# A change to a kernel

A Trainium2 kernel in raw Bass. Each change is traced through the code before it is run; then its result is given, and at the end why.

## The inputs

From the reference program:

~~~python
kernel_name = 'mk_lm_tower_d1_tok_ids256_r4_ffdf00'
~~~

The reference program's inputs, by name, type and shape:

~~~text
x: int32 [2, 2048]
mask_BS_i0_1: int32 [2, 2048]
itok_BS_0_299: int32 [2, 2048]
L0_tok_skill_w: float32 [21]
L0_tok_skill_b: float32 [21]
L0_tok_att_w: float32 [21]
L0_tok_att_b: float32 [21]
L0_tok_mast_w: float32 [22]
L0_tok_mast_b: float32 [22]
L0_tok_proj_w: float32 [64, 64]
L0_tok_proj_b: float32 [64]
L0_attn_W_in: float32 [256, 64]
L0_attn_conv_w: float32 [128, 128]
L0_attn_conv_b: float32 [128]
L0_attn_x_proj_w: float32 [2, 48, 128]
L0_attn_dt_w: float32 [2, 128, 16]
L0_attn_dt_b: float32 [2, 128]
L0_attn_A_logs: float32 [256, 16]
L0_attn_Ds: float32 [256]
L0_attn_ln_w: float32 [128]
L0_attn_ln_b: float32 [128]
L0_attn_W_out: float32 [64, 128]
L0_ffn_route_id: int32 [64]
L0_ffn_Wi: float32 [128, 64]
L0_ffn_bi: float32 [128]
L0_ffn_Wr: float32 [2, 16, 128, 128]
L0_ffn_br: float32 [2, 16, 128]
L0_ffn_Ws: float32 [2, 1, 128, 128]
L0_ffn_bs: float32 [2, 1, 128]
L0_ffn_Wo: float32 [64, 128]
L0_ffn_bo: float32 [64]
~~~

## The kernel

This version passes the check below. Parts that the changes do not touch are left out, as marked.

~~~python
from contextlib import ExitStack
import concourse.bass as bass
from concourse import mybir
F32 = mybir.dt.float32
BF16 = mybir.dt.bfloat16
I32 = mybir.dt.int32
U16 = mybir.dt.uint16
ALU = mybir.AluOpType
ACT = mybir.ActivationFunctionType
AX = mybir.AxisListType
ds = bass.ds
B, L = 2, 2048
NSK = 75
E = 64
DI = 128
K = 2
N = 16
R = 16
HID = 128
NX = 16
NL = 2
NR = 64
TG = B * L // NR
T = B * L
NC = T // 128
CB = L // 128
HC = 512
CQ = L // HC
NSEG = B * K * CQ
TB = HC // 128
PG = 32
NP = N // 2
NA = 2
CN = 4
CB_ = N // CN
NCR = 3
NPV = 3
NH = N // 2
NF = 4
FR = 3 * 3 * NF
BR = 96
EPS = 1e-5
XMAX = 39.0
Q = T // HC
# ... lines 45 to 57 stand in the diff
    k = r // CQ
    return b, k, b * CQ + (r if k == 0 else K * CQ - 1 - r)
def bursts(s):
    if s == 0:
        return {1: (0, 3), 3: (1, 0), 6: (1, 1), 9: (1, 2), 13: (1, 3)}
    return {n: (s + 1, i) for i, n in enumerate((0, 4, 8, 13))} if s + 1 < NSEG else {}
def copies(s):
    if s == 0:
        at = {(0, 2): (0, 0, 0, 0), (0, 3): (2, 2, 2, 2), (1, 0): (4, 4, 5, 5), (1, 1): (7, 7, 8, 8),
              (1, 2): (10, 10, 11, 11), (1, 3): (14, 14, 15, 15)}
    elif s + 1 < NSEG:
        at = {(s + 1, i): (4 * i + 2, 4 * i + 2, 4 * i + 3, 4 * i + 3) for i in range(4)}
# ... lines 70 to 76 stand in the diff
            return ctx.enter_context(nc.sbuf_tensor(name, shape, dt))
        def sem(name):
            return ctx.enter_context(nc.semaphore(name))
        ps = ctx.enter_context(nc.psum_tensor("ps", [128, 8, 512], F32))
        cf = sb("cf", [128, CFW])
        cbf = sb("cbf", [128, CBW], BF16)
# ... lines 83 to 94 left out
        wi_ = sb("wi_", [128, HID])
        si = sb("si", [HID, NL, HID])
        wo_ = sb("wo_", [HID, 128])
        brh = sb("brh", [BR, NL * HID], BF16)
        brp = sb("brp", [BR, NL * HID], BF16)
        rtb = sb("rtb", [BR, NR], I32)
        ohr = sb("ohr", [BR, NR], BF16)
        rt = sb("rt", [1, NR], I32)
        rtw = sb("rtw", [1, 4, NR])
        slot = sb("slot", [1, NR], I32)
        dsum = sb("dsum", [DI, 1])
        eps = sb("eps", [128, 1])
# ... lines 107 to 114 stand in the diff
        val = sb("val", [128, 3, NC])
        ss = sb("ss", [128, 3, NC])
        gram = sb("gram", [128, NF * NF])
        wpair = sb("wpair", [E, NF, NF])
        w2 = sb("w2", [E, FR])
        gx = sb("gx", [DI, FR])
        GC = 3 * 128
        g36 = sb("g36", [FR, GC], BF16)
# ... lines 123 to 129 stand in the diff
        dut = sb("dut", [128, 2, TB, DI])
        bd = sb("bd", [128, TB, N, PG])
# ... lines 132 to 134 left out
        NBIG = 2 * N * HC + NPV * 2 * HC + NCR * CN * HC
        big = sb("big", [128, NBIG])
# ... lines 137 to 151 stand in the diff
        dw = big[0:R, 16768:17024].rearrange("p (k d) -> p k d", k=K)
        br = big[0:BR, 17024:17280]
        brr = big[0:BR, 17280:17536]
        rest = big[:, 17536:17792].rearrange("p (v f) -> p v f", v=2)
        sq, rs, tt, hn, fa, fb = (hb[:, 0, 3 + 2 * w:5 + 2 * w, :] for w in range(6))
# ... lines 157 to 176 stand in the diff
        xz_ready, xz_done = sem("xz_ready"), sem("xz_done")
        x_ready, x_min, x_exp, x_ln, x_delta, x_du = (sem(n) for n in (
            "dt_ready", "dt_clamped", "dt_exp", "dt_ln", "delta", "du"))
        dut_ready, dut_copied, bt_ready, d_built = (sem(n) for n in (
            "du_t", "du_t_copied", "b_t", "b_diag"))
        c_ready, c_copied, carried = sem("c_rows"), sem("c_rows_copied"), sem("carried")
        c_stored = [sem(f"c_stored{q}") for q in range(Q)]
        c_loaded = [sem(f"c_spread{r}") for r in range(NCR)]
        b_ready, b_copied, b_copied_v, a_ready, scan_done = (sem(n) for n in (
            "b_ready", "b_copied", "b_copied_vector", "a_ready", "scan_done"))
        p_done, sum_done, y_taken = (sem(n) for n in (
            "p_done", "sum_done", "y_taken"))
        q_sq, q_var, q_ln, q_rs, q_t1, q_t, q_o = (sem(n) for n in (
            "y_squared", "y_var", "y_ln", "y_rstd", "y_scaled", "y_gated", "o_ready"))
        q_sq2, q_var2, q_ln2, q_rs2, q_hn, q_w, q_f0, q_l0, q_f1, q_l1, q_f2, q_wo, q_out = (
# ... lines 192 to 197 stand in the diff
        def con(name, rows=128):
            a, b_ = CF[name]
            return cf[0:rows, a:b_]
# ... lines 201 to 203 left out
        def cb_view(ap):
            return ap.rearrange("p (b c) -> p c b", b=B)
# ... lines 206 to 215 left out
        def tokens(s):
            q = segment(s)[2]
            return slice(q * HC, (q + 1) * HC)
        def last(s):
            return HC - 1 if segment(s)[1] == 0 else 0
        def cbn(name, rows=128):
            a, b_ = CBF[name]
            return cbf[0:rows, a:b_]
# ... lines 224 to 235 stand in the diff
        dut_bank = [PB, YB] + [PB] * (NSEG - 2)
        bank_in, bank_var, bank_h1, bank_ffn = (0, 7), (1, 2), (3, 4), (5, 6)
# ... lines 238 to 240 left out
        def b_room(t, i, g):
            half = i // 2
            return hb[:, t % 2, half * NH:(half + 1) * NH, :].rearrange("p n (k t) -> p n k t", t=128)[
                :, :, 2 * (i % 2):2 * (i % 2) + 2, g * PG:(g + 1) * PG]
        block = ctx.enter_context(nc.Block())
# ... lines 246 to 267 stand in the diff
                    sp.wait_ge(c_copied, rows_copied(s))
                    sp.dma_start(crow[q], cst[:]).then_inc(c_stored[q], 16)
                    sp.wait_ge(c_stored[q], 16)
                for i in range(CB_):
                    blk = s * CB_ + i
                    opt_ge(sp, p_done, (blk - NCR + 1) * (CN // 2), blk >= NCR)
# ... lines 274 to 279 stand in the diff
                    experts(sp, 2 * qq + p + 2, p, 0)
                for p in range(2):
                    sp.wait_ge(q_out, 2 * qq + p + 1)
                    sp.dma_start(out[:, ds((2 * qq + p) * HC, HC)], z[0:E, ds((2 * qq + p) * HC, HC)]
                                 ).then_inc(out_stored, 16)
            for q in (Q - 2, Q - 1):
                sp.wait_ge(q_out, q + 1)
                sp.dma_start(out[:, q * HC:(q + 1) * HC], z[0:E, q * HC:(q + 1) * HC]).then_inc(out_stored, 16)
# ... lines 288 to 304 stand in the diff
                pool.tensor_tensor(du[:, s % 2, :], dl[:, s % 3, :], u[:, tokens(s)], ALU.mult).then_inc(x_du, 1)
            def pair(s, j):
                at = s * NP + j
                blk = s * CB_ + 2 * j // CN
                n = 2 * j % CN
                pool.wait_ge(c_loaded[blk % NCR], 16 * (blk // NCR + 1))
                opt_ge(pool, sum_done, 2 * (at - NPV + 1), at >= NPV)
                pool.wait_ge(scan_done, 2 * at + 2)
                pool.tensor_tensor(pv[:, at % NPV], hb[:, s % 2, 2 * j:2 * j + 2, :], cr[:, blk % NCR, n:n + 2, :],
                                   ALU.mult).then_inc(p_done, 1)
            gained(1)
            for s in range(NSEG):
                for j in range(NP):
# ... lines 318 to 323 stand in the diff
                    experts(pool, 2 * qq + p + 2, p, 1)
        @block.scalar
        def _(act):
# ... lines 327 to 337 stand in the diff
            act.wait_ge(set2, 1)
            act.activation(gx[:], ps[:, 7, GX], ACT.Copy).then_inc(set2_sb, 1)
            act.activation(gram[:], ps[:, 7, GRAM], ACT.Copy).then_inc(gram_sb, 1)
            act.wait_ge(s_late, 16 * 7)
            act.activation(na[:], al[:], ACT.Exp).then_inc(exp_a, 1)
            act.wait_ge(exp_a, 1)
            act.activation(na[:], na[:], ACT.Copy, scale=-1.0).then_inc(neg_a, 1)
            act.wait_ge(ss_ready, 4)
            act.activation(ss[:, 2, :], ss[:, 1, :], ACT.Ln).then_inc(rstd_ready, 1)
            act.wait_ge(rstd_ready, 1)
# ... lines 348 to 355 stand in the diff
                                   ).then_inc(xz_done, 1)
            act.preload_act_table_set("natural_log_exp_and_others")
# ... lines 358 to 362 left out
            def copy_c(s):
# ... lines 364 to 366 left out
                act.activation(cst[:], ps[0:K * N, c_bank[s], :], ACT.Copy).then_inc(c_copied, 1)
            def copy_dut(s):
                act.wait_ge(dut_ready, s + 1)
                opt_ge(act, b_ready, 4 * 4 * (s - 1), s > 1)
                act.activation(dut[:, s % 2].rearrange("p c d -> p (c d)"), ps[:, dut_bank[s], :], ACT.Copy
                               ).then_inc(dut_copied, 1)
            def copy_b(t, i, g):
# ... lines 374 to 377 left out
                act.activation(b_room(t, i, g), b_bank(g), ACT.Copy).then_inc(b_copied, 1)
            def carry_on(s, h):
                act.wait_ge(scan_done, s * N + NH * (h + 1))
                act.activation(carry[:, h * NH:(h + 1) * NH], hb[:, s % 2, h * NH:(h + 1) * NH, last(s + 1)], ACT.Copy
# ... lines 382 to 398 left out
            def early(n):
                for q in range(2):
                    step = n - 1 - q
                    if step == 0:
                        act.wait_ge(p_done, (NSEG - 1) * NP - 1)
                        act.wait_ge(carried, carries(NSEG - 1, 1))
# ... lines 405 to 429 left out
            act.wait_ge(neg_a, 1)
# ... lines 431 to 496 left out
            act.wait_ge(y_taken, taken(NSEG - 1))
# ... lines 498 to 513 left out
        @block.vector
        def _(dve):
# ... lines 516 to 586 stand in the diff
            dve.wait_ge(ss_ready, 1)
            dve.wait_ge(gram_sb, 1)
            dve.tensor_tensor(outg[:], outer[:], gram[:].unsqueeze(2).to_broadcast([128, NF * NF, NC]), ALU.mult
                              ).then_inc(ss_ready, 1)
            dve.wait_ge(ss_ready, 2)
            dve.tensor_reduce(ss[:, 0, :], outg[:].rearrange("p f c -> p c f"), AX.X, ALU.add).then_inc(ss_ready, 1)
            dve.wait_ge(ss_ready, 3)
            dve.tensor_scalar(ss[:, 1, :], ss[:, 0, :], 0.0, EPS, ALU.max, ALU.add).then_inc(ss_ready, 1)
            def in_parts(v, t0):
                fv = f2[:, v, :].rearrange("p (f c) -> p c f", f=NF)
                rv = rest[:, v, :].rearrange("p (f c) -> p c f", f=NF)
                def thrice(ap):
                    return ap.unsqueeze(2).to_broadcast([128, NC, 3, NF])
                dve.tensor_copy(parts[:, v, :, 0], thrice(fv)).then_inc(part_step, 1)
                dve.wait_ge(part_step, t0 + 1)
                dve.tensor_tensor(rv, fv, parts[:, v, :, 0, 0], ALU.subtract).then_inc(part_step, 1)
                dve.wait_ge(part_step, t0 + 2)
                dve.tensor_copy(parts[:, v, :, 1], thrice(rv)).then_inc(part_step, 1)
                dve.wait_ge(part_step, t0 + 3)
                dve.tensor_tensor(parts[:, v, :, 2], thrice(rv), parts[:, v, :, 1], ALU.subtract
                                  ).then_inc(part_step, 1)
            dve.wait_ge(rstd_ready, 2)
            dve.tensor_tensor(ftn, ft, ss[:, 0, :].unsqueeze(1).to_broadcast([128, NF, NC]), ALU.mult
                              ).then_inc(part_step, 1)
            dve.wait_ge(part_step, 1)
# ... lines 612 to 617 left out
            dve.wait_ge(s_late, 16 * 7)
            dve.tensor_tensor(dsum[:], chn("d0"), chn("d1"), ALU.add).then_inc(dsum_ready, 1)
            dve.wait_ge(dsum_ready, 1)
            dve.tensor_scalar(dcen[:], con("cen128"), dsum[:, 0:1], None, ALU.mult).then_inc(dcen_ready, 1)
            dve.tensor_reduce(pmean[:, 2:3], wou[:, 0:E], AX.X, ALU.add).then_inc(wou_step, 1)
            dve.wait_ge(wou_step, 1)
            dve.tensor_scalar(pmean[:, 3:4], pmean[:, 2:3], -1.0 / E, None, ALU.mult).then_inc(wou_step, 1)
            dve.wait_ge(wou_step, 2)
            dve.tensor_scalar(wou[:, E:2 * E], wou[:, 0:E], pmean[:, 3:4], None, ALU.add).then_inc(wou_step, 1)
            dve.tensor_copy(brh[:], br[:]).then_inc(bias_step, 1)
            dve.wait_ge(bias_step, 1)
            dve.scalar_tensor_tensor(brr[:], brh[:], con("mbr", BR)[:, 0:1], br[:], ALU.mult, ALU.add
                                     ).then_inc(bias_step, 1)
# ... lines 631 to 633 left out
            dve.scalar_tensor_tensor(brp[:], brh[:], con("mbr", BR)[:, 1:2], brr[:], ALU.mult, ALU.add
                                     ).then_inc(bias_step, 1)
            dve.tensor_scalar(ohr[:], rtb[:], con("eid", BR)[:, 0:1], con("eid", BR)[:, 1:2], ALU.is_equal, ALU.max
                              ).then_inc(bias_step, 1)
            dve.tensor_copy(rtw[:, 0, :], rt[:]).then_inc(route_step, 1)
            dve.wait_ge(route_step, 1)
            dve.tensor_scalar(rtw[:, 1, :], rtw[:, 0, :], 0.0, None, ALU.is_ge).then_inc(route_step, 1)
            dve.wait_ge(route_step, 2)
            dve.scalar_tensor_tensor(rtw[:, 2, :], rtw[:, 0, :], float(NX), rtw[:, 1, :], ALU.is_lt, ALU.mult
                                     ).then_inc(route_step, 1)
            dve.wait_ge(route_step, 3)
            dve.scalar_tensor_tensor(rtw[:, 3, :], rtw[:, 0, :], -float(NX), rtw[:, 2, :], ALU.add, ALU.mult
                                     ).then_inc(route_step, 1)
            dve.wait_ge(route_step, 4)
            dve.tensor_scalar(slot[:], rtw[:, 3, :], float(NX), None, ALU.add).then_inc(route_step, 1)
# ... lines 649 to 652 left out
            def clamped(s):
# ... lines 654 to 656 left out
                dve.tensor_scalar(xe[:], ps[:, dt_bank[s], :], chn(f"dt_b{k}"), XMAX,
                                  ALU.add, ALU.min).then_inc(x_min, 1)
            def delta(s):
                k = segment(s)[1]
                dve.wait_ge(x_ln, s + 1)
                dve.scalar_tensor_tensor(dl[:, s % 3, :], ps[:, dt_bank[s], :], chn(f"dt_b{k}"),
                                         xe[:], ALU.add, ALU.max).then_inc(x_delta, 1)
            def diagonal(s, i):
                dve.wait_ge(bt_ready, s + 1)
                opt_ge(dve, b_ready, 4 * (4 * (s - 1) + 3 + i // 2), s > 0)
                dve.tensor_tensor(bd[:, i], ps[:, SB_, i * N:(i + 1) * N].unsqueeze(2).to_broadcast([128, N, PG]),
                                  con("id32").unsqueeze(1).to_broadcast([128, N, PG]), ALU.mult).then_inc(d_built, 1)
# ... lines 669 to 671 left out
            def scan(s, n):
# ... lines 673 to 676 left out
                half = n // NH
                if n % NH == 0:
                    dve.wait_ge(b_copied, copied(s, 2 * half + 1, 4))
# ... lines 680 to 686 left out
            def early(n):
                for q in range(2):
                    step = n - 1 - q
                    if step == 4:
                        dve.wait_ge(q_rs, q + 1)
                        dve.scalar_tensor_tensor(tt[:, q, :], u[:, q * HC:(q + 1) * HC], chn("ln_w"), rs[:, q, :],
                                                 ALU.mult, ALU.mult).then_inc(q_t1, 1)
                    elif step == 5:
                        dve.wait_ge(q_t1, q + 1)
                        dve.scalar_tensor_tensor(tt[:, q, :], tt[:, q, :], chn("ln_b"), z[:, q * HC:(q + 1) * HC],
                                                 ALU.add, ALU.mult).then_inc(q_t, 1)
# ... lines 698 to 706 left out
            dve.tensor_tensor(du[:, 0, :], dl[:, 0, :], u[:, tokens(0)], ALU.mult).then_inc(x_du, 1)
# ... lines 708 to 732 left out
            def gated(qq):
                for p in range(2):
                    q = 2 * qq + p
                    dve.wait_ge(q_rs, q + 1)
                    dve.scalar_tensor_tensor(tt[:, p, :], u[:, ds(q * HC, HC)], chn("ln_w"), rs[:, p, :],
                                             ALU.mult, ALU.mult).then_inc(q_t1, 1)
                for p in range(2):
                    q = 2 * qq + p
                    dve.wait_ge(q_t1, q + 1)
                    dve.scalar_tensor_tensor(tt[:, p, :], tt[:, p, :], chn("ln_b"), z[:, ds(q * HC, HC)],
                                             ALU.add, ALU.mult).then_inc(q_t, 1)
            def normed(qq):
                for p in range(2):
                    dve.wait_ge(q_rs2, 2 * qq + p + 1)
                    dve.tensor_tensor(hn[E:128, p, :], ps[E:128, bank_h1[p], :], rs[E:128, p, :], ALU.mult
                                      ).then_inc(q_hn, 1)
            def result(qq):
                for p in range(2):
                    q = 2 * qq + p
                    h = z[0:E, ds(q * HC, HC)]
                    dve.wait_ge(q_wo, q + 1)
                    dve.scalar_tensor_tensor(h, ps[0:E, bank_ffn[p], :], chn("bo", E), h, ALU.add, ALU.add
# ... lines 755 to 757 left out
                normed(qq + 1)
                result(qq)
# ... lines 760 to 789 stand in the diff
            for k in range(K):
# ... lines 791 to 814 stand in the diff
                                     parts[:, v, 8 * c0 + i].rearrange("p i j f -> p (i j f)"), cbn("ident"))
# ... lines 816 to 822 stand in the diff
            for w in range(2):
                wt = g36[:, 128 + w * DI:128 + (w + 1) * DI]
                for i in range(Q):
# ... lines 826 to 830 left out
                    if w * Q + i in (3, 5, 7, 9):
                        c0 = (w * Q + i - 3) // 2
                        pe.wait_ge(part_step, 9)
# ... lines 834 to 874 left out
            def burst(t, i):
# ... lines 876 to 879 left out
                pe.wait_ge(dut_copied, t + 2 if i == 3 and 0 < t < NSEG - 1 else t + 1)
                pe.wait_ge(d_built, t * TB + 2 * (i % 2) + 2)
                ns = slice(i // 2 * NH, (i // 2 + 1) * NH)
                for k in range(2):
                    blk = 2 * (i % 2) + k
# ... lines 885 to 898 left out
            def add_up(s, j):
                at = s * NP + j
                pe.wait_ge(p_done, at + 1)
# ... lines 902 to 927 left out
            def early(n):
                for q in range(2):
                    step = n - 1 - q
                    if step == 1:
                        pe.wait_ge(q_sq, q + 1)
                        pe.matmul(ps[:, early_var[q], :], con("one128"), sq[:, q, :], start=True, stop=True
# ... lines 934 to 940 left out
                    elif step == 8:
                        pe.wait_ge(q_sq2, q + 1)
                        pe.matmul(ps[:, early_var[q], :], con("one64")[E:128, :], sq[E:128, q, :],
# ... lines 944 to 948 left out
            def layer(l, qq, p):
                q = 2 * qq + p
                src, ready, done = ((fa, q_f0, q_l0), (fb, q_f1, q_l1))[l]
                bank = bank_ffn[p]
# ... lines 953 to 960 stand in the diff
                for g in range(GQ):
                    m = pe.matmul(ps[:, bank, g * TG:(g + 1) * TG], we[:, p * GQ + g, l, :],
                                  src[:, p, g * TG:(g + 1) * TG], start=False, stop=(g == GQ - 1))
# ... lines 964 to 993 left out
            for s in range(NSEG):
                for n in range(N):
# ... lines 996 to 1003 left out
                    if n == 10 and s + 2 < NSEG:
                        b_t(s + 2)
                    if n == (9 if s == 0 else 8) and s + 2 < NSEG and segment(s + 2)[1] == 0:
# ... lines 1007 to 1009 left out
                    if n == 11 and s + 2 < NSEG:
                        du_t(s + 2)
                    if s == NSEG - 1:
                        early(n)
            for j in range(NP - 2, NP):
                add_up(NSEG - 1, j)
# ... lines 1016 to 1023 left out
def constants():
    import numpy as np
    cf = np.zeros((128, CFW), np.float32)
    def put(name, a):
        cf[:a.shape[0], CF[name][0]:CF[name][0] + a.shape[1]] = a
# ... lines 1029 to 1038 stand in the diff
    put("m36", part_masks(np.arange(FR) // NF % 3))
    r = np.arange(BR)
# ... lines 1041 to 1052 stand in the diff
    from concourse.bass_utils import run_bass_kernel_spmd as _run
    x = {n: np.asarray(v) for n, v in inputs.items()}
    a = {n[8:]: v for n, v in x.items() if n.startswith("L0_attn_")}
    f = {n[7:]: v for n, v in x.items() if n.startswith("L0_ffn_")}
    t = {n[7:]: v for n, v in x.items() if n.startswith("L0_tok_")}
    f32 = np.float32
    def toks(v):
# ... lines 1060 to 1066 stand in the diff
    m[0:n0, 3], m[n0:n1, 3], m[n1:E, 3] = t["skill_b"], t["att_b"], t["mast_b"]
    m[E, 3] = 1.0
    xp = a["x_proj_w"]
    bb = np.concatenate([f["br"].transpose(1, 0, 2), f["bs"].transpose(1, 0, 2)], 0).reshape(NX + 1, NL * HID)
# ... lines 1071 to 1077 stand in the diff
        "projt": np.pad(np.concatenate([t["proj_w"].T, t["proj_b"][None]], 0), ((0, 0), (0, 128 - E))),
        "wint": a["W_in"].T, "convt": a["conv_w"].T,
        "xbt": xp[:, R:R + N].transpose(2, 0, 1), "xct": xp[:, R + N:].transpose(2, 0, 1).reshape(DI, K * N),
        "xdt": xp[:, :R].transpose(1, 0, 2), "dtw": a["dt_w"].transpose(2, 0, 1),
        "alog": a["A_logs"].reshape(K, DI, N).transpose(1, 0, 2).reshape(DI, K * N),
        "wout": np.pad(a["W_out"].T, ((0, 0), (0, 128 - E))), "wit": np.pad(f["Wi"].T, ((128 - E, 0), (0, 0))),
        "ws": f["Ws"][:, 0].transpose(2, 0, 1), "wo": np.pad(f["Wo"].T, ((0, 0), (0, 128 - E))),
        "wr": f["Wr"].transpose(1, 3, 0, 2), "brb": np.tile(np.pad(bb, ((0, 31 - NX), (0, 0))), (3, 1)),
        "route": route, "routeb": np.tile(route, (BR, 1)),
    }
    arrays = {n: np.ascontiguousarray(v) for n, v in arrays.items()}
    nc = _bacc.Bacc("TRN2", target_bir_lowering=False, num_devices=1)
    args = [nc.dram_tensor(n, v.shape, mybir.dt.from_np(v.dtype), kind="ExternalInput").ap()
            for n, v in arrays.items()]
    args.append(nc.dram_tensor("wsum", (NX + 1, HID, NL, HID), F32, kind="Internal").ap())
    args.append(nc.dram_tensor("crow", (Q, K * N, HC), F32, kind="Internal").ap())
    args.append(nc.dram_tensor("h_t", (E, T), F32, kind="ExternalOutput").ap())
    bass_lm_tower(nc, *args)
    r = _run(nc, [arrays], core_ids=[0])
    return np.ascontiguousarray(r.results[0]["h_t"].T).reshape(B, L, E)
~~~

## The check

Each version is built for the chip and then run in the instruction-level simulator with its race detector on. The run must end, and the outputs must be finite and agree with the reference within bounds. A version can fail by a data race, a semaphore race, a deadlock, NaN or inf, wrong values, a read of memory that it has not written, or a refusal by the build. The simulator fills memory that was never written with NaN and refuses most reads of bytes that still belong to an earlier tile.

## Change 1, to the kernel above

~~~diff
--- before.py
+++ after.py
@@ -45,13 +45,13 @@
 GQ = HC // TG
 CF = {}
 _at = 0
-for _n, _w in (("iota", NSK), ("ident", 128), ("tri", 128), ("cen128", 128), ("one128", 128), ("one64", 128),
-               ("m36", 2), ("mbr", 2), ("eid", 2), ("indf", CB * CB), ("id32", PG)):
+for _n, _w in (("iota", NSK), ("iotap", 1), ("ident", 128), ("cen128", 128), ("one128", 128), ("one64", 128),
+               ("m36", 2), ("mbr", 2), ("eid", 2), ("id32", PG)):
     CF[_n] = (_at, _at + _w)
     _at += _w
 CFW = _at
-CBF = {"tri": (0, 128), "ind": (128, 128 + CB * CB), "ident": (128 + CB * CB, 256 + CB * CB)}
-CBW = 256 + CB * CB
+CBF = {"tri": (0, 128), "ident": (128, 256)}
+CBW = 256
 CHN = ["conv_b", "dt_b0", "dt_b1", "d0", "d1", "ln_w", "ln_b", "bi", "bo"]
 def segment(s):
     b, r = divmod(s, K * CQ)
@@ -70,7 +70,7 @@
     else:
         at = {}
     return [(n, t, i, g) for (t, i), steps in at.items() for g, n in enumerate(steps)]
-def bass_lm_tower(nc, tok, consts, constb, cmask, chan, tokm, projt, wint, convt, xbt, xct, xdt, dtw, alog, wout, wit,
+def bass_lm_tower(nc, tok, tokrow, consts, constb, chan, tokm, projt, wint, convt, xbt, xct, xdt, dtw, alog, wout, wit,
                   ws, wo, wr, brb, route, routeb, wsum, crow, out):
     with ExitStack() as ctx:
         def sb(name, shape, dt=F32):
@@ -107,8 +107,6 @@
         ysv = sb("ysv", [DI, CQ - 1, HC])
         tk = sb("tk", [128, 2, NC], I32)
         tf = sb("tf", [128, 2, NC])
-        tot = sb("tot", [CB, B * NSK], BF16)
-        totr = sb("totr", [CB, B * NSK])
         f2 = sb("f2", [128, 2, NF * NC])
         ft = f2[:, 0, :].rearrange("p (f c) -> p f c", f=NF)
         ftn = f2[:, 1, :].rearrange("p (f c) -> p f c", f=NF)
@@ -123,7 +121,6 @@
         f36 = sb("f36", [FR, T], BF16)
         u = sb("u", [DI, T])
         z = sb("z", [DI, T])
-        wall = z[:].rearrange("p (x l j) -> p x l j", x=NX, l=NL)
         dcen = sb("dcen", [DI, DI])
         dl = sb("dl", [DI, 3, HC])
         du = sb("du", [DI, 2, HC])
@@ -137,15 +134,19 @@
         hb = big[:, 0:2 * N * HC].rearrange("p (r n t) -> p r n t", r=2, n=N)
         pv = big[:, 2 * N * HC:NBIG - NCR * CN * HC].rearrange("p (r n t) -> p r n t", r=NPV, n=2)
         cr = big[:, NBIG - NCR * CN * HC:NBIG].rearrange("p (r n t) -> p r n t", r=NCR, n=CN)
-        oh = big[:, 0:1200].bitcast(BF16).rearrange("p (c b s) -> p c b s", c=CB, b=B)
-        ohq = big[:, 1200:3600].rearrange("p (c b s) -> p c b s", c=CB, b=B)
-        prod = big[:, 3600:8400].rearrange("p (w c b s) -> p w c b s", w=2, c=CB, b=B)
+        qrow = big[:, 0:T].bitcast(I32)
+        oh = big[:, 4096:5296].bitcast(BF16).rearrange("p (c b s) -> p c b s", c=CB, b=B)
+        eq = big[:, 5296:7344].bitcast(BF16).rearrange("p (c t) -> p c t", c=NC)
         f36n = big[0:FR, 8400:10448].bitcast(BF16)
+        oht = big[0:NSK, 13648:15696].bitcast(BF16)
+        vr = big[:, 12624:12688].bitcast(BF16).rearrange("p (c v) -> p c v", v=4)
+        pp = big[0:NSK, 12688:12768].bitcast(BF16).rearrange("p (b c v) -> p b c v", b=B, v=5)
+        rem = big[:, 12768:12864].rearrange("p (v c) -> p v c", v=3)
+        prs = big[0:NSK, 12864:12928].rearrange("p (v b c) -> p v b c", v=2, b=B)
+        wall = big[:, 19456:23552].rearrange("p (x l j) -> p x l j", x=NX, l=NL)
         parts = big[:, 10448:11600].bitcast(BF16).rearrange("p (v c i j f) -> p v c i j f", v=2, c=NC, i=3, j=3)
         outer = big[:, 11600:12112].rearrange("p (f c) -> p f c", c=NC)
         outg = big[:, 12112:12624].rearrange("p (f c) -> p f c", c=NC)
-        cm = big[0:CB, 12624:13648].bitcast(BF16)
-        cmf = big[0:CB, 13648:15696]
         gwr = big[0:FR, 15696:15696 + GC]
         gwh = big[0:FR, 15696 + GC:15696 + 2 * GC].bitcast(BF16).rearrange("p (r c) -> p r c", r=2)
         xd = big[0:R, 16512:16768].rearrange("p (k d) -> p k d", k=K)
@@ -157,20 +158,22 @@
         fc = hb[:, 0, 0:2, :]
         wes = sb("wes", [HID, 2 * GQ * NL * HID])
         we = wes[:].rearrange("p (r l j) -> p r l j", r=2 * GQ, l=NL)
-        s_tok, s_con, s_cm, s_w, s_late = (sem(n) for n in (
-            "tok_loaded", "consts_loaded", "cmask_loaded", "weights_loaded", "late_loaded"))
+        s_tok, s_con, s_w, s_late = (sem(n) for n in (
+            "tok_loaded", "consts_loaded", "weights_loaded", "late_loaded"))
+        s_row = [sem(f"tokrow_loaded{b}") for b in range(B)]
         s_iota = sem("iota_loaded")
         s_cb, s_si, s_wall, wall_summed, wsum_stored = (sem(n) for n in (
             "constb_loaded", "shared_loaded", "experts_in", "experts_summed", "experts_stored"))
-        cmf_ready, neg_a, exp_a = sem("cmf_ready"), sem("neg_a"), sem("exp_a")
+        neg_a, exp_a = sem("neg_a"), sem("exp_a")
         proj_c, set1, set1_sb, set2, set2_sb, set3 = (sem(n) for n in (
             "proj_centred", "setup1", "setup1_copied", "setup2", "setup2_copied", "setup3"))
         g_step, bias_step, route_step, dsum_ready, dcen_ready, si_ready = (sem(n) for n in (
             "g_step", "bias_step", "route_step", "dsum_ready", "dcen_ready", "si_ready"))
         pair_ready, gram_ready, gram_sb, wou_step = (sem(n) for n in (
             "pair_ready", "gram_ready", "gram_copied", "wou_step"))
-        tok_f, onehot, onehot_r, tot_ready, tot_sb, cum_ready, cum_used = (sem(n) for n in (
-            "tok_float", "onehot", "onehot_r", "totals", "totals_copied", "cum_ready", "cum_used"))
+        tok_f, onehot, onehot_t, tri_ready, values, equal, before, split, looked = (sem(n) for n in (
+            "tok_float", "onehot", "onehot_t", "tri_ready", "values", "equal", "counts_before", "counts_split",
+            "looked_up"))
         feat, ss_ready, rstd_ready = (sem(n) for n in ("features", "ss_ready", "rstd_ready"))
         eps_set = sem("eps_set")
         part_step, fts_ready, fts_copied = (sem(n) for n in ("part_step", "parts_t", "parts_t_copied"))
@@ -192,6 +195,7 @@
             sem(n) for n in ("h1_squared", "h1_var", "h1_ln", "h1_rstd", "h1_normed", "wi_ready", "f0_ready",
                              "l0_ready", "f1_ready", "l1_ready", "f2_ready", "wo_ready", "out_ready"))
         we_loaded = [[sem(f"experts_loaded{p}{half}") for half in range(2)] for p in range(2)]
+        we_first = [sem(f"experts_first{p}") for p in range(2)]
         out_stored = sem("out_stored")
         W2, WDT = slice(0, FR), slice(FR, FR + K * DI)
         GX, GRAM = slice(WDT.stop, WDT.stop + FR), slice(WDT.stop + FR, WDT.stop + FR + NF * NF)
@@ -224,12 +228,13 @@
         def opt_ge(eng, s, v, ok):
             if ok:
                 eng.wait_ge(s, v)
+        def expert(eng, q, p, g, loaded):
+            e = eng.value_load(slot[0:1, ds(q * GQ + g, 1)], min_val=0, max_val=NX)
+            eng.dma_start(we[:, p * GQ + g, :, :], wsum[ds(e, 1)].rearrange("o i l j -> i (o l) j")
+                          ).then_inc(loaded, 16)
         def experts(eng, q, p, half):
             for i in range(GQ // 2):
-                g = half * (GQ // 2) + i
-                e = eng.value_load(slot[0:1, ds(q * GQ + g, 1)], min_val=0, max_val=NX)
-                eng.dma_start(we[:, p * GQ + g, :, :], wsum[ds(e, 1)].rearrange("o i l j -> i (o l) j")
-                              ).then_inc(we_loaded[p][half], 16)
+                expert(eng, q, p, half * (GQ // 2) + i, we_loaded[p][half])
         YB, AB, PB, SB_ = 0, 1, 1 + NA, 7
         dt_bank = [AB, AB + 1] + [SB_] * (NSEG - 2)
         c_bank = [YB] + [SB_] * (NSEG - 1)
@@ -246,22 +251,21 @@
         @block.sync
         def _(sp):
             sp.dma_start(tk[:], tok).then_inc(s_tok, 16)
-            sp.dma_start(cf[:, 0:NSK], consts[:, 0:NSK]).then_inc(s_iota, 16)
+            sp.dma_start(cf[:, 0:NSK + 1], consts[:, 0:NSK + 1]).then_inc(s_iota, 16)
+            sp.dma_start(qrow[:, 0:L], tokrow[:, 0:L].partition_broadcast(128)).then_inc(s_row[0], 16)
             sp.dma_start(cbf[:], constb.bitcast(BF16)).then_inc(s_cb, 16)
-            sp.dma_start(cm[:], cmask.bitcast(BF16)).then_inc(s_cm, 16)
-            sp.dma_start(cf[:, NSK:CFW], consts[:, NSK:CFW]).then_inc(s_con, 16)
+            sp.dma_start(qrow[:, L:T], tokrow[:, L:T].partition_broadcast(128)).then_inc(s_row[1], 16)
+            sp.dma_start(cf[:, NSK + 1:CFW], consts[:, NSK + 1:CFW]).then_inc(s_con, 16)
             sp.dma_start(si[:], ws).then_inc(s_si, 16)
             for dst, src in ((al, alog), (wou, wout), (wi_, wit), (wo_, wo), (br, brb), (rtb, routeb), (rt, route)):
                 sp.dma_start(dst[:], src).then_inc(s_late, 16)
             sp.dma_start(wall, wr.rearrange("x i l j -> i x l j")).then_inc(s_wall, 16)
             sp.wait_ge(si_ready, 1)
-            sp.wait_ge(wall_summed, 1)
+            sp.wait_ge(wall_summed, 4)
             sp.dma_start(wsum[0:NX].rearrange("x i l j -> i x l j"), wall).then_inc(wsum_stored, 16)
             sp.dma_start(wsum[NX], si[:]).then_inc(wsum_stored, 16)
             sp.wait_ge(route_step, 5)
             sp.wait_ge(wsum_stored, 32)
-            for q in range(2):
-                experts(sp, q, q, 0)
             for s in range(NSEG):
                 _, k, q = segment(s)
                 if k == 0:
@@ -274,6 +278,9 @@
                     src = crow[q, k * N + i * CN:k * N + (i + 1) * CN, :].rearrange("n t -> (n t)")
                     sp.dma_start(cr[:, blk % NCR].rearrange("p n t -> p (n t)"), src.partition_broadcast(128)
                                  ).then_inc(c_loaded[blk % NCR], 16)
+                    if NSEG // 2 <= s < NSEG // 2 + 2 * GQ // CB_:
+                        e = blk - NSEG // 2 * CB_
+                        expert(sp, e // GQ, e // GQ, e % GQ, we_first[e // GQ])
             with sp.Fori(0, Q // 2 - 1) as qq:
                 for p in range(2):
                     sp.wait_ge(q_l1, 2 * qq + p + 1)
@@ -288,17 +295,19 @@
             sp.wait_ge(out_stored, 16 * Q)
         @block.gpsimd
         def _(pool):
-            pool.wait_ge(s_cm, 16)
-            pool.tensor_copy(cmf[:], cm[:]).then_inc(cmf_ready, 1)
-            pool.wait_ge(s_con, 16)
+            pool.wait_ge(s_iota, 16)
+            for i in range(4):
+                pool.wait_ge(s_row[i // 2], 16)
+                cols = slice(i * T // 4, (i + 1) * T // 4)
+                pool.tensor_scalar(oht[:, cols], qrow[0:NSK, cols], con("iotap", NSK), None, ALU.is_equal
+                                   ).then_inc(onehot_t, 1)
+            pool.wait_ge(part_step, 9)
             pool.wait_ge(si_ready, 1)
             pool.wait_ge(s_wall, 16)
-            pool.tensor_tensor(wall, wall, si[:].unsqueeze(1).to_broadcast([HID, NX, NL, HID]), ALU.add
-                               ).then_inc(wall_summed, 1)
-            pool.wait_ge(route_step, 5)
-            pool.wait_ge(wsum_stored, 32)
-            for q in range(2):
-                experts(pool, q, q, 1)
+            for i in range(4):
+                w = wall[:, i * NX // 4:(i + 1) * NX // 4]
+                pool.tensor_tensor(w, w, si[:].unsqueeze(1).to_broadcast([HID, NX // 4, NL, HID]), ALU.add
+                                   ).then_inc(wall_summed, 1)
             def gained(s):
                 pool.wait_ge(x_delta, s + 1)
                 opt_ge(pool, dut_ready, s - 1, s > 1)
@@ -318,6 +327,8 @@
                     pair(s, j)
                     if j == (3 if s == 0 else 2) and s + 2 < NSEG:
                         gained(s + 2)
+            pool.wait_ge(route_step, 5)
+            pool.wait_ge(wsum_stored, 32)
             with pool.Fori(0, Q // 2 - 1) as qq:
                 for p in range(2):
                     pool.wait_ge(q_l1, 2 * qq + p + 1)
@@ -327,11 +338,9 @@
             for dst, src in ((tm, tokm), (pt, projt), (win, wint), (cvt, convt), (xb, xbt), (xc, xct), (xd, xdt),
                              (dw, dtw), (ch, chan)):
                 act.dma_start(dst[:], src).then_inc(s_w, 16)
-            act.wait_ge(tot_ready, 1)
-            act.activation(tot[:], ps[0:CB, 0, 0:B * NSK], ACT.Copy).then_inc(tot_sb, 1)
+            act.wait_ge(s_cb, 16)
+            act.activation(ps[:, 5, 0:128], cbn("tri"), ACT.Copy).then_inc(tri_ready, 1)
             act.preload_act_table_set("natural_log_exp_and_others")
-            act.wait_ge(tot_ready, 2)
-            act.activation(totr[:], ps[0:CB, 0, 256:256 + B * NSK], ACT.Copy).then_inc(tot_sb, 1)
             act.wait_ge(set1, 1)
             act.activation(w2[:], ps[0:E, 7, W2], ACT.Copy).then_inc(set1_sb, 1)
             act.activation(wdt[:], ps[:, 7, WDT].rearrange("p (k d) -> p k d", k=K), ACT.Copy).then_inc(set1_sb, 1)
@@ -348,8 +357,6 @@
             act.activation(ss[:, 0, :], ss[:, 2, :], ACT.Exp, scale=-0.5).then_inc(rstd_ready, 1)
             act.preload_act_table_set("silu_and_others")
             for w, (dst, bias) in enumerate(((u, chn("conv_b")), (z, 0.0))):
-                if w == 1:
-                    act.wait_ge(wsum_stored, 32)
                 for i in range(Q):
                     act.wait_ge(xz_ready, w * Q + i + 1)
                     act.activation(dst[:, i * HC:(i + 1) * HC], ps[:, 4 + i % 4, :], ACT.Silu, bias=bias
@@ -516,71 +523,93 @@
             dve.memset(eps[:], EPS).then_inc(eps_set, 1)
             dve.wait_ge(s_tok, 16)
             dve.tensor_copy(tf[:], tk[:]).then_inc(tok_f, 1)
+            dve.wait_ge(tok_f, 1)
+            dve.tensor_scalar(val[:, 0, :], tf[:, 0, :], 0.0, None, ALU.is_ge).then_inc(feat, 1)
+            dve.wait_ge(feat, 1)
+            dve.scalar_tensor_tensor(ft[:, 3, :], tf[:, 0, :], float(NSK), val[:, 0, :], ALU.is_lt, ALU.mult
+                                     ).then_inc(feat, 1)
+            dve.wait_ge(feat, 2)
+            dve.tensor_copy(vr[:, :, 3], ft[:, 3, :]).then_inc(values, 1)
+            dve.tensor_tensor(rem[:, 0, :], tf[:, 1, :], ft[:, 3, :], ALU.mult).then_inc(values, 1)
+            dve.wait_ge(values, 2)
+            dve.tensor_copy(vr[:, :, 2], rem[:, 0, :]).then_inc(values, 1)
+            dve.wait_ge(values, 3)
+            dve.tensor_tensor(rem[:, 1, :], rem[:, 0, :], vr[:, :, 2], ALU.subtract).then_inc(values, 1)
+            dve.wait_ge(values, 4)
+            dve.tensor_copy(vr[:, :, 1], rem[:, 1, :]).then_inc(values, 1)
+            dve.wait_ge(values, 5)
+            dve.tensor_tensor(vr[:, :, 0], rem[:, 1, :], vr[:, :, 1], ALU.subtract).then_inc(values, 1)
             dve.wait_ge(s_iota, 16)
-            dve.wait_ge(tok_f, 1)
             iot = con("iota").unsqueeze(1).unsqueeze(1).to_broadcast([128, CB, B, NSK])
             qv = cb_view(tf[:, 0, :]).unsqueeze(3).to_broadcast([128, CB, B, NSK])
-            rv = cb_view(tf[:, 1, :]).unsqueeze(3).to_broadcast([128, CB, B, NSK])
             dve.tensor_tensor(oh, iot, qv, ALU.is_equal).then_inc(onehot, 1)
-            dve.wait_ge(onehot, 1)
-            dve.tensor_tensor(ohq, oh, rv, ALU.mult).then_inc(onehot_r, 1)
-            def counts(w, i):
-                n = min(3, CB - 3 * i)
-                dve.wait_ge(cum_ready, 6 * w + i + 1)
-                dve.tensor_tensor(prod[:, w, 3 * i:3 * i + n].rearrange("p c b s -> p (c b s)"),
-                                  ps[:, 1 + i, 0:n * B * NSK],
-                                  oh[:, 3 * i:3 * i + n].rearrange("p c b s -> p (c b s)"), ALU.mult
-                                  ).then_inc(cum_used, 1)
-            for i in range(6):
-                counts(0, i)
+            dve.memset(pp, 0.0).then_inc(split, 1)
+            def same(c):
+                dve.scalar_tensor_tensor(eq[:, c, :], qrow[:, c * 128:(c + 1) * 128], tf[:, 0, c:c + 1],
+                                         ps[:, 5, 0:128], ALU.is_equal, ALU.mult).then_inc(equal, 1)
+            dve.wait_ge(tri_ready, 1)
+            dve.wait_ge(s_row[0], 16)
+            for c in range(CB):
+                same(c)
             dve.wait_ge(s_w, 16 * 9)
             dve.tensor_reduce(pmean[0:E + 1, 0:1], pt[:, 0:E], AX.X, ALU.add).then_inc(proj_c, 1)
             dve.wait_ge(proj_c, 1)
             dve.tensor_scalar(pmean[0:E + 1, 1:2], pmean[0:E + 1, 0:1], -1.0 / E, None, ALU.mult).then_inc(proj_c, 1)
             dve.wait_ge(proj_c, 2)
             dve.tensor_scalar(pt[:, E:2 * E], pt[:, 0:E], pmean[0:E + 1, 1:2], None, ALU.add).then_inc(proj_c, 1)
-            dve.wait_ge(cum_used, 6)
-            dve.tensor_reduce(cb_view(ft[:, 1, :]), prod[:, 0], AX.X, ALU.add).then_inc(feat, 1)
-            dve.tensor_scalar(val[:, 0, :], tf[:, 0, :], 0.0, None, ALU.is_ge).then_inc(feat, 1)
-            dve.wait_ge(feat, 2)
-            dve.scalar_tensor_tensor(ft[:, 3, :], tf[:, 0, :], float(NSK), val[:, 0, :], ALU.is_lt, ALU.mult
-                                     ).then_inc(feat, 1)
-            dve.wait_ge(feat, 3)
-            dve.tensor_tensor(ft[:, 0, :], tf[:, 0, :], ft[:, 3, :], ALU.mult).then_inc(feat, 1)
+            ahead = ps[0:NSK, 2, 0:4 * NC].rearrange("p (b c v) -> p b c v", b=B, v=4)[:, :, 1:CB]
+            ppc = pp[:, :, 1:CB]
+            dve.wait_ge(before, 1)
+            dve.wait_ge(split, 1)
+            dve.tensor_copy(ppc[:, :, :, 0], ahead[:, :, :, 3]).then_inc(split, 1)
+            dve.tensor_reduce(prs[:, 0, :, 1:CB], ahead[:, :, :, 0:3], AX.X, ALU.add).then_inc(split, 1)
+            dve.wait_ge(split, 2)
+            dve.tensor_tensor(ppc[:, :, :, 1], ahead[:, :, :, 3], ppc[:, :, :, 0], ALU.subtract).then_inc(split, 1)
+            dve.wait_ge(split, 3)
+            dve.tensor_copy(ppc[:, :, :, 2], prs[:, 0, :, 1:CB]).then_inc(split, 1)
+            dve.wait_ge(split, 5)
+            dve.tensor_tensor(prs[:, 1, :, 1:CB], prs[:, 0, :, 1:CB], ppc[:, :, :, 2], ALU.subtract
+                              ).then_inc(split, 1)
+            dve.wait_ge(split, 6)
+            dve.tensor_copy(ppc[:, :, :, 3], prs[:, 1, :, 1:CB]).then_inc(split, 1)
+            dve.wait_ge(split, 7)
+            dve.tensor_tensor(ppc[:, :, :, 4], prs[:, 1, :, 1:CB], ppc[:, :, :, 3], ALU.subtract).then_inc(split, 1)
             dve.wait_ge(set1_sb, 1)
             dve.tensor_tensor(wpair[:], w2[:, 0:NF].unsqueeze(2).to_broadcast([E, NF, NF]),
                               w2[:, 0:NF].unsqueeze(1).to_broadcast([E, NF, NF]), ALU.mult).then_inc(pair_ready, 1)
-            counts(1, 0)
-            counts(1, 1)
-            dve.tensor_scalar(val[:, 0, :], ft[:, 1, :], 1.0, None, ALU.max).then_inc(feat, 1)
-            dve.wait_ge(feat, 5)
-            dve.reciprocal(val[:, 1, :], val[:, 0, :]).then_inc(feat, 1)
-            counts(1, 2)
-            dve.wait_ge(s_con, 16)
-            dve.wait_ge(s_si, 16)
-            dve.tensor_tensor(si[:], si[:], con("ident").unsqueeze(1).to_broadcast([HID, NL, HID]), ALU.add
-                              ).then_inc(si_ready, 1)
-            counts(1, 3)
-            dve.wait_ge(cum_used, 9)
-            dve.tensor_reduce(cb_view(val[:, 2, :])[:, 0:9], prod[:, 1, 0:9], AX.X, ALU.add).then_inc(feat, 1)
+            dve.wait_ge(s_row[1], 16)
+            for c in range(CB, NC):
+                same(c)
+            dve.tensor_tensor(ft[:, 0, :], tf[:, 0, :], ft[:, 3, :], ALU.mult).then_inc(feat, 1)
             gp = ps[0:FR, 0, 0:GC]
             dve.wait_ge(set3, 1)
             dve.tensor_copy(gwh[:, 0, :], gp).then_inc(g_step, 1)
             dve.wait_ge(g_step, 1)
             dve.scalar_tensor_tensor(gwr[:], gwh[:, 0, :], con("m36", FR)[:, 0:1], gp, ALU.mult, ALU.add
                                      ).then_inc(g_step, 1)
-            counts(1, 4)
             dve.wait_ge(g_step, 2)
             dve.tensor_copy(gwh[:, 1, :], gwr[:]).then_inc(g_step, 1)
             dve.wait_ge(g_step, 3)
             dve.scalar_tensor_tensor(g36[:], gwh[:, 1, :], con("m36", FR)[:, 1:2], gwr[:], ALU.mult, ALU.add
                                      ).then_inc(g_step, 1)
-            counts(1, 5)
-            dve.wait_ge(cum_used, 12)
-            dve.tensor_reduce(cb_view(val[:, 2, :])[:, 9:CB], prod[:, 1, 9:CB], AX.X, ALU.add).then_inc(feat, 1)
-            dve.wait_ge(feat, 8)
+            dve.wait_ge(s_con, 16)
+            dve.wait_ge(s_si, 16)
+            dve.tensor_tensor(si[:], si[:], con("ident").unsqueeze(1).to_broadcast([HID, NL, HID]), ALU.add
+                              ).then_inc(si_ready, 1)
+            got = ps[:, 1, 0:9 * NC].rearrange("p (c v) -> p c v", v=9)
+            dve.wait_ge(looked, 2)
+            dve.tensor_reduce(ft[:, 1, :], got[:, :, 3:6], AX.X, ALU.add).then_inc(feat, 1)
+            dve.tensor_reduce(rem[:, 1, :], got[:, :, 0:3], AX.X, ALU.add).then_inc(feat, 1)
+            dve.tensor_reduce(rem[:, 2, :], got[:, :, 6:9], AX.X, ALU.add).then_inc(feat, 1)
+            dve.wait_ge(feat, 4)
+            dve.tensor_scalar(val[:, 0, :], ft[:, 1, :], 1.0, None, ALU.max).then_inc(feat, 1)
+            dve.wait_ge(feat, 6)
+            dve.tensor_tensor(val[:, 2, :], rem[:, 1, :], rem[:, 2, :], ALU.add).then_inc(feat, 1)
+            dve.wait_ge(feat, 7)
+            dve.reciprocal(val[:, 1, :], val[:, 0, :]).then_inc(feat, 1)
+            dve.wait_ge(feat, 9)
             dve.tensor_tensor(ft[:, 2, :], val[:, 2, :], val[:, 1, :], ALU.mult).then_inc(feat, 1)
-            dve.wait_ge(feat, 9)
+            dve.wait_ge(feat, 10)
             dve.tensor_tensor(outer[:].rearrange("p (f g) c -> p f g c", f=NF),
                               ft.unsqueeze(2).to_broadcast([128, NF, NF, NC]),
                               ft.unsqueeze(1).to_broadcast([128, NF, NF, NC]), ALU.mult).then_inc(ss_ready, 1)
@@ -760,30 +789,28 @@
             result(Q // 2 - 1)
         @block.tensor
         def _(pe):
-            def totals(data, ones, col):
-                for i in range(CB):
-                    m = pe.matmul(ps[0:CB, 0, col:col + B * NSK], ones[:, i * CB:(i + 1) * CB],
-                                  data[:, i].rearrange("p b s -> p (b s)"), start=(i == 0), stop=(i == CB - 1))
-                m.then_inc(tot_ready, 1)
-            def counts(w, g):
-                t_in, m_in, data, before = ((cbn("tri"), cm, oh, tot), (con("tri"), cmf, ohq, totr))[w]
-                if w == 1:
-                    pe.wait_ge(cum_used, g + 1)
-                for i in range(3 * g, min(3 * g + 3, CB)):
-                    dst = ps[:, 1 + g, (i % 3) * B * NSK:(i % 3 + 1) * B * NSK]
-                    pe.matmul(dst, t_in, data[:, i].rearrange("p b s -> p (b s)"), start=True, stop=False)
-                    m = pe.matmul(dst, m_in[:, i * 128:(i + 1) * 128], before[:], start=False, stop=True)
-                m.then_inc(cum_ready, 1)
-            pe.wait_ge(s_cb, 16)
+            pe.wait_ge(values, 6)
             pe.wait_ge(onehot, 1)
-            totals(oh, cbn("ind"), 0)
-            pe.wait_ge(s_cm, 16)
-            pe.wait_ge(tot_sb, 1)
-            for g in range(6):
-                counts(0, g)
-            pe.wait_ge(s_con, 16)
-            pe.wait_ge(onehot_r, 1)
-            totals(ohq, con("indf"), 256)
+            for b in range(B):
+                for c in range(CB - 1):
+                    at = b * CB + c
+                    m = pe.matmul(ps[0:NSK, 2, 4 * (at + 1):4 * (b + 1) * CB].rearrange("p (c v) -> p c v", v=4),
+                                  oh[:, c, b, :], vr[:, at, :].unsqueeze(1).to_broadcast([128, CB - 1 - c, 4]),
+                                  start=(c == 0), stop=(c == CB - 2))
+            m.then_inc(before, 1)
+            def count(c):
+                pe.wait_ge(equal, c + 1)
+                pe.matmul(ps[:, 1, 9 * c:9 * c + 4], eq[:, c, :], vr[:, c, :], start=True, stop=True)
+            def look_up(b):
+                pe.wait_ge(split, 8)
+                for c in range(b * CB, (b + 1) * CB):
+                    if c % (CB // 2) == 0:
+                        pe.wait_ge(onehot_t, c // (CB // 2) + 1)
+                    m = pe.matmul(ps[:, 1, 9 * c + 4:9 * c + 9], oht[:, c * 128:(c + 1) * 128], pp[:, b, c % CB, :],
+                                  start=True, stop=True)
+                m.then_inc(looked, 1)
+            for c in range(CB):
+                count(c)
             pe.wait_ge(s_w, 16 * 9)
             pe.wait_ge(proj_c, 3)
             pe.matmul(ps[0:E, 7, W2], pt[:, E:2 * E], tm[:], start=True, stop=True)
@@ -791,24 +818,21 @@
                 at = WDT.start + k * DI
                 m = pe.matmul(ps[:, 7, at:at + DI], xd[:, k, :], dw[:, k, :], start=True, stop=True)
             m.then_inc(set1, 1)
-            pe.wait_ge(tot_sb, 2)
-            pe.wait_ge(cmf_ready, 1)
-            counts(1, 0)
-            counts(1, 1)
+            pe.wait_ge(s_con, 16)
             pe.wait_ge(set1_sb, 2)
             pe.wait_ge(pair_ready, 1)
             pe.matmul(ps[:, 7, GX], win[:, 0:DI], w2[:], start=True, stop=True)
             pe.matmul(ps[:, 7, GRAM], con("one64", E), wpair[:].rearrange("p f g -> p (f g)"),
                       start=True, stop=True).then_inc(set2, 1)
-            counts(1, 2)
-            counts(1, 3)
+            look_up(0)
+            for c in range(CB, NC):
+                count(c)
             pe.wait_ge(set2_sb, 1)
             pe.matmul(ps[0:FR, 0, 0:128], tm[:], pt[:], start=True, stop=True)
             pe.matmul(ps[0:FR, 0, 128:128 + DI], gx[:], cvt[:], start=True, stop=True)
             pe.matmul(ps[0:FR, 0, 128 + DI:128 + 2 * DI], w2[:], win[:, DI:2 * DI], start=True, stop=True
                       ).then_inc(set3, 1)
-            counts(1, 4)
-            counts(1, 5)
+            look_up(1)
             def parts_t(v, c0):
                 for i in range(8):
                     m = pe.transpose(ps[0:FR, c0, :].bitcast(BF16)[:, i * 128:(i + 1) * 128],
@@ -816,7 +840,7 @@
                 m.then_inc(fts_ready, 1)
             pe.wait_ge(part_step, 5)
             pe.wait_ge(g_step, 4)
-            pe.wait_ge(cum_used, 12)
+            pe.wait_ge(s_cb, 16)
             pe.wait_ge(gram_sb, 1)
             for c0 in range(4):
                 parts_t(1, c0)
@@ -953,8 +977,11 @@
                 if l == 0:
                     if not isinstance(qq, int) or qq > 0:
                         pe.wait_ge(q_out, q - 1)
-                    for half in range(2):
-                        pe.wait_ge(we_loaded[p][half], 16 * (GQ // 2) * (qq + 1))
+                    if qq == 0:
+                        pe.wait_ge(we_first[p], 16 * GQ)
+                    else:
+                        for half in range(2):
+                            pe.wait_ge(we_loaded[p][half], 16 * (GQ // 2) * qq)
                 pe.wait_ge(ready, q + 1)
                 pe.matmul(ps[:, bank, :].rearrange("p (g t) -> p g t", t=TG), brp[:, l * HID:(l + 1) * HID],
                           ohr[:, ds(q * GQ, GQ)].unsqueeze(2).to_broadcast([BR, GQ, TG]), start=True, stop=False)
@@ -1029,10 +1056,11 @@
     i = np.arange(128)
     eye = np.eye(128, dtype=np.float32)
     put("ident", eye)
-    put("tri", (i[:, None] <= i[None, :]).astype(np.float32))
+    tri = (i[:, None] <= i[None, :]).astype(np.float32)
     put("cen128", eye - np.float32(1 / DI))
     put("one128", np.full((128, 128), 1 / DI, np.float32))
     put("one64", np.full((128, 128), 1 / E, np.float32))
+    put("iotap", i[:, None].astype(np.float32))
     put("iota", np.tile(np.arange(NSK, dtype=np.float32), (128, 1)))
     def part_masks(part):
         return np.stack([-1.0 * (part >= 1), -1.0 * (part >= 2)], 1).astype(np.float32)
@@ -1041,12 +1069,8 @@
     put("mbr", part_masks(r // 32))
     e = r % 32
     put("eid", np.stack([np.where(e < NX, e, -1e9), 1.0 * (e == NX)], 1).astype(np.float32))
-    put("indf", np.tile(np.eye(CB, dtype=np.float32).reshape(1, -1), (128, 1)))
     put("id32", (i[:, None] % PG == np.arange(PG)[None, :]).astype(np.float32))
-    cm = (np.arange(CB)[:, None, None] < np.arange(CB)[None, :, None]) * np.ones((1, 1, 128))
-    cb = np.concatenate([cf[:, slice(*CF[n])] for n in ("tri", "indf", "ident")], 1)
-    one = 0x3F80
-    return cf, (cb * one).astype(np.uint16), (cm.reshape(CB, CB * 128) * one).astype(np.uint16)
+    return cf, (np.concatenate([tri, eye], 1) * 0x3F80).astype(np.uint16)
 def kernel(**inputs):
     import numpy as np
     import concourse.bacc as _bacc
@@ -1060,7 +1084,7 @@
         return v.reshape(B, CB, 128).transpose(2, 0, 1).reshape(128, NC)
     def col(v):
         return np.concatenate([v, np.zeros(128 - v.shape[0], f32)])
-    cf, cb, cm = constants()
+    cf, cb = constants()
     m = np.zeros((E + 1, NF), f32)
     n0, n1 = t["skill_w"].shape[0], t["skill_w"].shape[0] + t["att_w"].shape[0]
     m[0:n0, 0], m[n0:n1, 1], m[n1:E, 2] = t["skill_w"], t["att_w"], t["mast_w"]
@@ -1071,7 +1095,7 @@
     route = f["route_id"].reshape(1, NR)
     arrays = {
         "tok": np.stack([toks(x["x"]), toks(x["mask_BS_i0_1"])], 1),
-        "consts": cf, "constb": cb, "cmask": cm,
+        "tokrow": x["x"].reshape(1, T), "consts": cf, "constb": cb,
         "chan": np.stack([a["conv_b"], a["dt_b"][0], a["dt_b"][1], a["Ds"][:DI], a["Ds"][DI:], a["ln_w"], a["ln_b"],
                           f["bi"], col(f["bo"])], 1),
         "tokm": np.tile(m, (1, FR // NF)),
~~~

### Trace

1. Hunks in order.
- Constants: `iotap` added, `tri` and `indf` leave `CF`; `CBF` becomes tri 0:128, ident 128:256, `CBW` 256.
- Signature: `tokrow` added, `cmask` dropped. `tot`, `totr` go; `wall` leaves `z`.
- Views on `big`: `qrow`, `oh`, `eq`, `oht`, `vr`, `pp`, `rem`, `prs`, `wall`.
- Semaphores: seven go; `s_row[2]`, `onehot_t`, `tri_ready`, `values`, `equal`, `before`, `split`, `looked`, `we_first[2]` come.
- SP: two broadcast loads, `wall_summed` 4, first experts loaded among the `cr` loads.
- Pool: builds `oht`, sums `wall` in four parts, late waits.
- ScalarE: `tri` into bank 5; waits on totals and on `wsum_stored` go.
- VectorE: new value split, `same`, prefix split, reductions.
- TensorE: prefix sums in bank 2, counts and look-ups in bank 1; `layer` waits changed.
- Host: constants and arrays.

2. View sizes. CB=16, NC=32, B=2, NSK=75. `oh` 1200 words = 2400 bf16 = 16·2·75. `eq` 2048 words = 4096 = 32·128. `oht` 2048 words = 4096. `vr` 64 words = 128 = 32·4. `pp` 80 words = 160 = 2·16·5. `rem` 96 = 3·32; `prs` 64 = 2·2·16; `wall` 4096 = 16·2·128. All rearranges fit.

3. Do the views overlap? In order: 0–4096, 4096–5296, 5296–7344, `f36n` 8400–10448, `parts` to 11600, `outer`, `outg` to 12624, `vr` 12688, `pp` 12768, `rem` 12864, `prs` 12928, `oht` 13648–15696, `gwr` from 15696. Disjoint. NBIG = 16384+3072+6144 = 25600, so `cr` starts at 19456 and `wall` fills its slots 0 and 1 exactly. The first `cr` load follows `sp.wait_ge(wsum_stored, 32)` on SP, the full count of two stores, so both reads of `wall` have ended.

4. ScalarE no longer waits on `wsum_stored` before writing `z`. That wait guarded `wall` inside `z`; `wall` has moved, so nothing is left to guard.

5. Constants. `iota` is columns 0:75 and `iotap` 75:76; `consts[:, 0:NSK + 1]` loads both under `s_iota`. Pool waits it before `con("iotap", NSK)`. VectorE now uses `con("m36", FR)` before its own `wait_ge(s_con, 16)`. Is the read unordered? VectorE waits `set3` first, and TensorE passes `pe.wait_ge(s_con, 16)` before incrementing it. Ordered.

6. `values`: vr3→1, rem0→2, vr2→3, rem1→4, vr1→5, vr0→6. Each reader waits its number: rem1 waits 3, vr1 waits 4, vr0 waits 5. `rem0` needs `ft[:, 3]`, covered by feat 2. TensorE waits 6.

7. Prefix matmuls, bank 2. b=0, c=0: columns 4:64, `start=True`. c=7: columns 32:64. c=14: 60:64, stop. b=1, c=0: columns 68:128, `start=True`, which clears the bank's bits; group b=0 has ended, and the Trainium skill's PSUM page says only bits are cleared, not data. Chunk k therefore holds the sum of chunks before k. Rhs broadcast [128, 15−c, 4] matches the output [75, 15−c, 4]. Last writes to inner columns carry stop=False; the same page gives `last_mm` no effect.

8. `split`: memset 1, pp0 2, prs0 3, pp1 4, pp2 5, prs1 6, pp3 7, pp4 8. pp1 waits 2; pp2 waits 3; prs1 waits 5; pp3 waits 6; pp4 waits 7; look-up waits 8. Chunk 0 of `pp` is zero from the memset, so no NaN is read.

9. `same(c)`: in0 `qrow` int32, scalar `tf[:, 0, c:c+1]` fp32, in1 PSUM bank 5, one PSUM input only. It writes (token_t == token_p)·(p≤t), the stationary form needed. `tri_ready` and `s_row[0]` precede it; `s_row[1]` precedes c=16..31. ScalarE writes bank 5 in fp32, a 4-byte dtype, after `s_cb`. Invalid ids have zero rows in `vr` and no column in `oht`, so their counts are 0 and the clamp to 1 holds.

10. Bank 1. Count c writes 9c:9c+4, look-up 9c+4:9c+9, so columns 0:288 are all written. Each matmul is its own group, so cleared bits do no harm. `got` 3:6 = in-chunk count + two count parts; 0:3 and 6:9 are the sums. VectorE waits `looked` 2, TensorE's last write to the bank before the transposes. The transposes reuse banks 0–3 after `part_step` 5 and `g_step` 4; the VectorE reads of bank 1 lie behind feat 4, 6, 10, and those of bank 2 behind split 8.

11. `feat`: 1 val, 2 ft3, 3 ft0, 4 ft1, 5 rem1, 6 rem2, 7 val0, 8 val2, 9 reciprocal, 10 ft2. Waits 4, 6, 7, 9, 10 name the right ones. `rem1` is overwritten after its old reader, since `looked` lies behind TensorE's wait on values 6.

12. Deadlock? TensorE order: before, count 0–15, set1, set2, look_up(0), count 16–31, set3, look_up(1). VectorE: same 0–15, `proj_c`, split, pair, same 16–31, set3 use, si, looked. Set2 needs `pair_ready`, given before VectorE waits `set3`. Pool's `onehot_t` needs only loads; c=24 needs 4 and there are 4. Pool then waits `part_step` 9 (1+4+4), on a VectorE chain that needs no `wsum_stored`. SP waits for `wall_summed` 4 before any `crow` work. No cycle.

13. Later `hb` writes over `qrow`, `eq`, `oht`: TensorE's reads precede `looked`, and Pool's reads of `qrow` precede `onehot_t` 4. Features, transposes and projections follow from these, so segment 0 is behind them.

14. First experts. NSEG=16, GQ=8, CB_=4: s from 8 to 11, e = blk−32 = 0..15, eight loads for each p. `we_first[p]` reaches 128 = 16·GQ. `slot` is ready by `route_step` 5, which SP waited. Loop loads for 2qq+p+2 give 64 per half, so index qq≥1 needs 64·qq, which matches. Pool waits `route_step` and `wsum_stored` before its loop.

15. `if qq == 0` in `layer`: if qq is a loop value, Python decides this at build time. A truthy comparison object would wait only on `we_first` and leave reloads unordered; a loop value starting at 0 would wait for 0. The existing `or qq > 0` clause suggests that index 0 comes as a plain int, but the call lines are left out. This stays open.

16. `tokrow[:, 0:L].partition_broadcast(128)` has source [1, 2048], where the `crow` source is flattened to one dimension first. If the result kept the 1, its shape would be [128,1,2048] against [128,2048]. The Trainium skill does not say how the builder treats it. Source and destination hold equal elements either way. Open.

17. Semaphores grow by four net; SBUF shrinks by `tot` and `totr` and by the columns that `cf` and `cbf` lose. Neither limit comes nearer in a way that matters.

18. Weighing. All printed counts, regions and banks close. The riskiest new access is `cr` over `wall`, closed by `sp.wait_ge(wsum_stored, 32)`. Remaining risk is the build-time comparison of step 15 (a race on `we`) and the broadcast shape of step 16 (a refusal), neither shown by a printed line. The forecast is a pass.

Verdict before the run: it passes the check (chance of passing: 71 in 100).

### Result

The version passed the check. It also gave the right result on a Trainium2 chip.

## Why change 1 passed

A near version failed with a data race:

~~~text
RaceCondition: Single-core race (core 0)
READ(cf) without proper synchronization with prior op WRITE(cf) that updates consts_loaded to 16, but this READ only waited on consts_loaded >= 0. The prior op is SDMA packets on HWDGE queue of SP (qSPDynamicHW) engines 0,1,2,3,4,5,6,7,8,9,10,11,12,13,14,15 (#5 on engine 0).
Prior Instruction I-57 :  SP DMACopy out=[dt.float32@cf_set+76:[[626, 128], [1, 550]]] in=[dt.float32@consts_set+76:[[626, 128], [1, 550]]] queue=qSPDynamicHW mode=Copy oob_is_err=True cce_op=AluOpType.bypass single_packet=False ant_dge_precooked=True  update:S[consts_loaded]+=16
[cut]
~~~

From that version to this one (the hunks that bear on the fault; 4 others are left out):

~~~diff
--- before.py
+++ after.py
@@ -818,4 +819,5 @@
                 m = pe.matmul(ps[:, 7, at:at + DI], xd[:, k, :], dw[:, k, :], start=True, stop=True)
             m.then_inc(set1, 1)
+            pe.wait_ge(s_con, 16)
             pe.wait_ge(set1_sb, 2)
             pe.wait_ge(pair_ready, 1)
~~~

The easiest place to break was the late load of `cf`. Change 1 removed TensorE's `totals(ohq, con("indf"), 256)` and with it the `pe.wait_ge(s_con, 16)` that stood before it. The set2 matmul still reads `con("one64", E)`, and VectorE now reads `con("m36", FR)` before its own `s_con` wait.

The new `pe.wait_ge(s_con, 16)` ahead of `pe.wait_ge(set1_sb, 2)` covers both. TensorE waits itself, and VectorE waits for `set3`, which TensorE signals after that wait.

The near version lacks this line. Its message names the DMA writing `cf` from column 76, width 550 (626 − 76, the `NSK + 1:CFW` load), and a read that had only `consts_loaded >= 0`. The one differing line printed here is this wait on `s_con`; the four other hunks are left out. The message shown does not name the reader: likely the `one64` matmul, the first TensorE read of those columns in the printed lines. In the kernel before change 1 the wait before `totals(ohq, ...)` protected it.

The rule comes from the message and from the skill's DMA page: only the full completion count of 16 says that the data has landed.

What the four hunks that are left out change is not shown here.

The trace in hindsight. Step 5 decided it: it found VectorE's early `m36` read and closed it by TensorE's `pe.wait_ge(s_con, 16)` before `set3`, the line the near version lacks. It did not name the nearer read, `con("one64", E)` in set2, which the same wait covers. One detail of step 3 is false: only one of the two stores reads `wall`, since `sp.dma_start(wsum[NX], si[:])` reads `si`, so "both reads of `wall`" is one read; its conclusion stands, because the count of 32 covers both stores. The pass settles the doubts of step 15 (`if qq == 0`, which rested on left-out calls of `layer`) and step 16 (the `partition_broadcast` shape, left to the builder): neither stops this version. The column bound 76, the net four semaphores and the 128 and 64 expert counts recount correctly.

To carry over. When a change deletes an early block, list the DMA waits that go with it and check every later read of that buffer on the same engine, and on engines that were ordered only through it.
